# A change to a kernel

A Trainium2 kernel in Tile for eight cores. Each change is traced through the code before it is run; then its result is given, and at the end why.

## The inputs

From the reference program:

~~~python
kernel_name = 'mk_sandwich_d1_jaxref_r4_b49a8e'
~~~

The reference program's inputs, by name, type and shape, before any split over the cores:

~~~text
L0_attn_input_tensor: bfloat16 [8, 1024, 256]
L0_attn_Wx: bfloat16 [512, 256]
L0_attn_Wz: bfloat16 [512, 256]
L0_attn_conv_w: bfloat16 [512, 1, 4]
L0_attn_conv_b: bfloat16 [512]
L0_attn_Wb: bfloat16 [512, 512]
L0_attn_Wc: bfloat16 [512, 512]
L0_attn_Wdt: bfloat16 [8, 512]
L0_attn_b_dt: bfloat16 [8]
L0_attn_log_a: bfloat16 [8]
L0_attn_d_param: bfloat16 [8]
L0_attn_gn_w: bfloat16 [512]
L0_attn_gn_b: bfloat16 [512]
L0_attn_Wout: bfloat16 [256, 512]
L0_ffn_w1: bfloat16 [1024, 256]
L0_ffn_b1: bfloat16 [1024]
L0_ffn_w2: bfloat16 [256, 1024]
L0_ffn_b2: bfloat16 [256]
~~~

## The kernel

This version passes the check below.

~~~python
import ml_dtypes
import numpy as np
import concourse.bass as bass
from concourse import mybir
from concourse.libnrt import PhysicalAddress, logical_to_physical_core_id
from concourse.replica_groups import get_dma_mask_from_physical
AF = mybir.ActivationFunctionType
OP = mybir.AluOpType
BF = mybir.dt.bfloat16
F32 = mybir.dt.float32
EPS = 1e-5
P = 128
def input_shard_spec():
    return {"L0_attn_input_tensor": (("core_a", "core_b", "hbm"), None, None)}
def _bc(ap, n):
    return ap.unsqueeze(len(ap.shape)).to_broadcast([*ap.shape, n])
def kernel(tc, ins, outs):
    nc = tc.nc
    out = outs[0]
    pe, dve, act, pool = nc.tensor, nc.vector, nc.scalar, nc.gpsimd
    x_in = ins["L0_attn_input_tensor"]
    Wx, Wz, Wb, Wc = (ins["L0_attn_" + n] for n in ("Wx", "Wz", "Wb", "Wc"))
    Wdt, Wout = ins["L0_attn_Wdt"], ins["L0_attn_Wout"]
    w1, w2 = ins["L0_ffn_w1"], ins["L0_ffn_w2"]
    xt = x_in[0].rearrange("(t p) d -> p t d", p=P)
    ii = np.arange(P)
    bf = ml_dtypes.bfloat16
    cf32 = np.zeros((P, 4, P), np.float32)
    cf32[:, 0] = ii[:, None] <= ii[None, :]
    cf32[:, 1] = ii[:, None] > ii[None, :]
    cf32[:, 2] = np.eye(P)
    cf32[:, 3] = (ii[:, None] // 64 == ii[None, :] // 64) / 64.0
    d_cf32 = nc.inline_tensor(cf32, name="c_f32")
    d_ident = nc.inline_tensor(np.eye(P).astype(bf), name="c_ident")
    cen = (np.eye(256) - 1.0 / 256).reshape(2, P, 256).transpose(1, 0, 2)
    d_cen = nc.inline_tensor(np.ascontiguousarray(cen).astype(bf), name="c_cen")
    rr = np.zeros((47, 4, 8, P), np.float32)
    for hp in range(4):
        rr[hp:12:4, hp] = 1.0
    for i in range(32):
        rr[15 + i, :, :, i::32] = 1.0
    d_rhs = nc.inline_tensor(rr.reshape(47, 4096).astype(bf), name="c_rhs")
    ll = np.ones((35, 8, 4, P), np.float32)
    for i in range(32):
        for b in range(4):
            ll[3 + i, :, b] = np.where(ii > 32 * b + i, -30000.0, 0.0)
    d_lhs = nc.inline_tensor(ll.reshape(35, 4096).astype(bf), name="c_lhs")
    with (
        tc.sbuf_pool(name="const", bufs=1) as cp,
        tc.sbuf_pool(name="work", bufs=2) as wp,
        tc.psum_pool(name="psA", bufs=4) as psA,
        tc.psum_pool(name="psY", bufs=2) as psY,
        tc.psum_pool(name="psS", bufs=2) as psS,
        tc.tile_pool(name="dram", bufs=1, space=bass.MemoryType.DRAM) as dp,
    ):
        def st(shape, dt, name):
            return cp.tile(shape, dt, name=name)
        def after(a, b):
            tc.add_manual_dep(a.ins, b.ins.name, mybir.DependencyInfo(mybir.DependencyClass.NoSync, mybir.DependencyReason.DATA), reason="order")
            return a
        ET = mybir.EngineType
        ssd_cm = tc.sbuf_pool(name="ssd", bufs=1)
        sp = ssd_cm.__enter__()
        x = st([P, 8, 256], BF, "x")
        ident = st([P, P], BF, "ident")
        cen = st([P, 2, 256], BF, "cen")
        cf = st([P, 4, P], F32, "cf")
        cw = st([P, 4, 4], BF, "cw")
        cb = st([P, 4], BF, "cb")
        wdt_n = st([8, 512], BF, "wdt_n")
        won = st([P, 2, 512], BF, "won")
        dpar = st([P, 4], BF, "dpar")
        loga = st([P, 8], BF, "loga")
        bdt = st([P, 8], BF, "bdt")
        gnw = st([P, 4], BF, "gnw")
        gnb = st([P, 4], BF, "gnb")
        b1 = st([P, 8], BF, "b1")
        b2 = st([P, 256], BF, "b2")
        w2n = st([P, 2, 1024], BF, "w2n")
        for q in range(4):
            (nc.scalar if q % 2 else nc.sync).dma_start(out=x[:, 2 * q:2 * q + 2, :], in_=xt[:, 2 * q:2 * q + 2, :])
        nc.gpsimd.dma_start(out=ident[:], in_=d_ident[:, :])
        lnt = nc.scalar.preload_act_table_set("natural_log_exp_and_others")
        nc.gpsimd.dma_start(out=cw[:], in_=ins["L0_attn_conv_w"][:, :, :].rearrange("(c p) o k -> p c (o k)", p=P))
        nc.gpsimd.dma_start(out=cb[:], in_=ins["L0_attn_conv_b"][:].rearrange("(c p) -> p c", p=P))
        for hh in range(2):
            nc.gpsimd.dma_start(out=dpar[hh * 64:(hh + 1) * 64, :], in_=ins["L0_attn_d_param"][:].rearrange("(a b) -> b a", b=2)[hh:hh + 1, :].to_broadcast([64, 4]))
        nc.gpsimd.dma_start(out=wdt_n[:], in_=Wdt[:, :])
        def load_T(w, rows, cols, name, eng):
            t = st([P, cols // P, rows], BF, name)
            for k in range(cols // P):
                eng.dma_start_transpose(out=t[:, k, :], in_=w[:, k * P:(k + 1) * P])
            return t
        wxT = load_T(Wx, 512, 256, "wxT", nc.sync)
        wzT = load_T(Wz, 512, 256, "wzT", nc.sync)
        rhsD = sp.tile([P, 4, 8, P], BF, name="rhsD")
        lhsD = sp.tile([P, 8, 4, P], BF, name="lhsD")
        nc.sync.dma_start(out=cf[:], in_=d_cf32[:, :, :])
        nc.sync.dma_start(out=bdt[:], in_=ins["L0_attn_b_dt"][:].unsqueeze(0).to_broadcast([P, 8]))
        nc.sync.dma_start(out=loga[:], in_=ins["L0_attn_log_a"][:].unsqueeze(0).to_broadcast([P, 8]))
        wbT = load_T(Wb, 512, 512, "wbT", nc.sync)
        wcT = load_T(Wc, 512, 512, "wcT", nc.sync)
        w1T = load_T(w1, 1024, 256, "w1T", nc.sync)
        tri, ups, idf, blk = (cf[:, i, :] for i in range(4))
        zt = st([P, 512], BF, "zt")
        dve.memset(zt[:], 0.0)
        xp = st([P, 4, 1028], BF, "xp")
        dve.memset(xp[:, :, 0:4], 0.0)
        mhalf = st([P, 8], F32, "mhalf")
        pool.memset(mhalf[:], -0.5)
        ones_bf = st([P, P], BF, "ones_bf")
        onesf = st([P, P], F32, "onesf")
        def warm(n):
            psw = psS.tile([P, 512], F32, name="pss")
            for i in range(n):
                pe.matmul(psw[:], lhsT=zt[:, 0:P], rhs=zt[:], start=True, stop=True)
        warm(10)
        def rstd(o, v, s=1.0):
            if s == 1.0:
                pool.tensor_scalar(out=o, in0=v, scalar1=EPS, scalar2=None, op0=OP.add)
            else:
                pool.tensor_scalar(out=o, in0=v, scalar1=s, scalar2=EPS, op0=OP.mult, op1=OP.add)
            return pool.tensor_tensor(out=o, in0=o, in1=mhalf[:, 0:o.shape[-1]], op=OP.pow)
        def ln_stats(src, mv):
            bst = wp.tile([P, 6], F32, name="bst", bufs=4)
            dve.bn_stats(out=bst[:], in_=src)
            dve.bn_aggr(out=mv, in_=bst[:])
        xnT = st([P, 2, 1024], BF, "xnT")
        mv1 = st([P, 8, 2], F32, "mv1")
        rs1 = st([P, 8], F32, "rs1")
        xn = st([P, 8, 256], BF, "xn")
        cwf = st([P, 16], F32, "cwf")
        cbf = st([P, 4], F32, "cbf")
        dpf = st([P, 4], F32, "dpf")
        dg = st([P, 8, P], BF, "dg")
        dgd = st([P, 4, P], BF, "dgd")
        epst = st([P, 1], F32, "epst")
        dve.memset(epst[:], EPS)
        def ln1_stats(q):
            q2 = slice(2 * q, 2 * q + 2)
            bst = [wp.tile([P, 6], F32, name="bst", bufs=4) for _ in range(2)]
            for i in range(2):
                dve.bn_stats(out=bst[i][:], in_=x[:, 2 * q + i, :])
            for i in range(2):
                dve.bn_aggr(out=mv1[:, 2 * q + i, :], in_=bst[i][:])
            act.activation(out=rs1[:, q2], in_=mv1[:, q2, 1], func=AF.Ln, bias=epst[:])
            return act.activation(out=rs1[:, q2], in_=rs1[:, q2], func=AF.Exp, scale=-0.5)
        def ln1_apply(q):
            ps = psY.tile([P, 2, 256], BF, name="psy")
            for t in (2 * q, 2 * q + 1):
                a = dve.tensor_scalar(out=xn[:, t, :], in0=x[:, t, :], scalar1=mv1[:, t, 0:1], scalar2=rs1[:, t:t + 1], op0=OP.subtract, op1=OP.mult)
                for k in range(2):
                    pe.transpose(ps[:, k, (t % 2) * P:(t % 2 + 1) * P], xn[:, t, k * P:(k + 1) * P], ident[:])
            return a, act.copy(out=xnT[:, :, q * 256:(q + 1) * 256], in_=ps[:])
        with tc.manual_schedule(engines={ET.Activation, ET.DVE}):
            ln1_stats(0)
            ln1_stats(1)
            ln1_apply(0)
            warm(3)
            ln1_apply(1)
            warm(3)
            ln1_stats(2)
            ln1_stats(3)
            ln1_apply(2)
            xnl, xnc = ln1_apply(3)
        pool.tensor_copy(cwf[:], cw[:].rearrange("p a b -> p (a b)"))
        pool.tensor_copy(cbf[:], cb[:])
        for i in range(8):
            pool.tensor_scalar(out=dg[:, i, :], in0=ident[:], scalar1=cwf[:, i:i + 1], scalar2=None, op0=OP.mult)
        pool.memset(ones_bf[:], 1.0)
        pool.memset(onesf[:], 1.0)
        inv_p = st([P, P], BF, "inv_p")
        pool.memset(inv_p[:], 1.0 / P)
        sz = st([P, 4, 1024], BF, "sz")
        xc = st([P, 4, 1024], BF, "xc")
        def proj(wT, src, kk, m, n):
            ps = psA.tile([P, 512], F32, name="psa")
            for k in range(kk):
                pe.matmul(ps[:], lhsT=wT[:, k, m * P:(m + 1) * P], rhs=src[:, k, n * 512:(n + 1) * 512], start=k == 0, stop=k == kk - 1)
            return ps
        def conv_pe(m, n):
            ps = psA.tile([P, 512], F32, name="psa")
            for j in range(4):
                pe.matmul(ps[:], lhsT=dg[:, m * 4 + j, :], rhs=xp[:, m, 1 + j + n * 512:1 + j + (n + 1) * 512], start=j == 0, stop=j == 3)
            act.activation(out=xc[:, m, n * 512:(n + 1) * 512], in_=ps[:], func=AF.Silu, bias=cbf[:, m:m + 1])
        cvl = None
        def conv_dve(m, n):
            nonlocal cvl
            acc = wp.tile([P, 512], F32, name="cacc", bufs=4)
            for j in range(4):
                src = xp[:, m, 1 + j + n * 512:1 + j + (n + 1) * 512]
                w = cwf[:, m * 4 + j:m * 4 + j + 1]
                if j == 0:
                    dve.tensor_scalar(out=acc[:], in0=src, scalar1=w, scalar2=None, op0=OP.mult)
                else:
                    cvl = dve.scalar_tensor_tensor(out=acc[:], in0=src, scalar=w, in1=acc[:], op0=OP.mult, op1=OP.add)
            return act.activation(out=xc[:, m, n * 512:(n + 1) * 512], in_=acc[:], func=AF.Silu, bias=cbf[:, m:m + 1])
        for n in range(2):
            for m in (2, 3, 0, 1):
                ps = proj(wxT, xnT, 2, m, n)
                o = (act.copy if m < 2 or n else dve.tensor_copy)(out=xp[:, m, 4 + n * 512:4 + (n + 1) * 512], in_=ps[:])
                after(o, xnc if m < 2 or n else xnl)
                xpl = o
        after(nc.scalar.preload_act_table_set("silu_and_others"), xpl)
        for n in range(2):
            for m in range(2 - n):
                conv_pe(m, n)
            for m in (2, 3, 1)[:2 + n]:
                last = conv_dve(m, n)
        pool.tensor_copy(dpf[:], dpar[:])
        for i in range(4):
            dgl = pool.tensor_scalar(out=dgd[:, i, :], in0=ident[:], scalar1=dpf[:, i:i + 1], scalar2=None, op0=OP.mult)
        late = []
        for hh in range(2):
            late.append(nc.gpsimd.dma_start(out=rhsD[hh * 64:hh * 64 + 47, :, :, :].rearrange("p h c i -> p (h c i)"), in_=d_rhs[:, :]))
            late.append(nc.gpsimd.dma_start(out=lhsD[hh * 64 + 12:hh * 64 + 47, :, :, :].rearrange("p c b j -> p (c b j)"), in_=d_lhs[:, :]))
        late.append(nc.gpsimd.dma_start(out=w2n[:], in_=w2[:, :].rearrange("(t p) k -> p t k", p=P)))
        late.append(nc.gpsimd.dma_start(out=cen[:], in_=d_cen[:, :, :]))
        late.append(nc.gpsimd.dma_start(out=won[:], in_=Wout[:, :].rearrange("(t p) k -> p t k", p=P)))
        late.append(nc.gpsimd.dma_start(out=gnw[:], in_=ins["L0_attn_gn_w"][:].rearrange("(c p) -> p c", p=P)))
        late.append(nc.gpsimd.dma_start(out=gnb[:], in_=ins["L0_attn_gn_b"][:].rearrange("(c p) -> p c", p=P)))
        late.append(nc.gpsimd.dma_start(out=b1[:], in_=ins["L0_ffn_b1"][:].rearrange("(c p) -> p c", p=P)))
        late.append(nc.gpsimd.dma_start(out=b2[:], in_=ins["L0_ffn_b2"][:].unsqueeze(0).to_broadcast([P, 256])))
        for d in late:
            after(d, dgl)
        for n in range(2):
            for m in range(4):
                ps = proj(wzT, xnT, 2, m, n)
                zl = act.activation(out=sz[:, m, n * 512:(n + 1) * 512], in_=ps[:], func=AF.Silu)
        xtk = sp.tile([P, 8, 512], BF, name="xtk")
        bw = sp.tile([P, 8, 512], BF, name="bw")
        def tok_major(dst, src, m):
            nc.sync.dma_start_transpose(out=dst[:, :, m * P:(m + 1) * P], in_=src[:, m, :])
        for m in range(4):
            tok_major(xtk, xc, m)
        wdtT = st([P, 4, 8], BF, "wdtT")
        pst = psS.tile([P, 4, 8], BF, name="pss")
        for k in range(4):
            pe.transpose(pst[:, k, :], wdt_n[:, k * P:(k + 1) * P], ident[0:8, 0:8])
        after(dve.tensor_copy(wdtT[:], pst[:]), cvl)
        bT = st([P, 4, 1024], BF, "bT")
        cT = st([P, 4, 1024], BF, "cT")
        def b_unit(m, n, e):
            ps = proj(wbT, xc, 4, m, n)
            return (act.copy if e is act else e.tensor_copy)(out=bT[:, m, n * 512:(n + 1) * 512], in_=ps[:])
        b_unit(0, 0, act)
        for m in (1, 2):
            after(b_unit(m, 0, dve), cvl)
        psd = psS.tile([P, 64], F32, name="pss")
        for c in range(8):
            for k in range(4):
                pe.matmul(psd[:, c * 8:(c + 1) * 8], lhsT=xc[:, k, c * P:(c + 1) * P], rhs=wdtT[:, k, :], start=k == 0, stop=k == 3)
        w1s = st([P, 2, 1024], BF, "w1s")
        w2s = st([P, 8, 256], BF, "w2s")
        woc = st([P, 4, 256], BF, "woc")
        al2 = st([P, 2], F32, "al2")
        cm = st([P, 2, 256], BF, "cm")
        def wprep(i):
            if i < 4:
                k = i // 2
                if i % 2 == 0:
                    act.activation(out=w1s[:, k, :], in_=w1T[:, k, :], func=AF.Sign)
                else:
                    return dve.tensor_tensor(out=w1T[:, k, :], in0=w1T[:, k, :], in1=w1s[:, k, :], op=OP.mult)
            elif i < 6:
                k = i - 4
                act.activation(out=w2s[:, 4 * k:4 * k + 4, :].rearrange("p a b -> p (a b)"), in_=w2n[:, k, :], func=AF.Abs, accum_out=al2[:, k:k + 1])
            else:
                k = i - 6
                act.activation(out=w2n[:, k, :], in_=w2n[:, k, :], func=AF.Sign)
        dt_order = tc.manual_schedule(engines={ET.DVE, ET.Activation})
        dt_order.__enter__()
        lnx = after(nc.scalar.preload_act_table_set("natural_log_exp_and_others"), last)
        after(lnx, zl)
        dtr = st([P, 2, 4, 8], F32, "dtr")
        for b in range(2):
            dve.tensor_tensor(out=dtr[:, b].rearrange("p a c -> p c a"), in0=psd[:].rearrange("p (c a b) -> p c a b", b=2, a=4)[:, :, :, b],
                              in1=bdt[:].rearrange("p (a b) -> p a b", b=2)[:, :, b].unsqueeze(1).to_broadcast([P, 8, 4]), op=OP.add)
        dts = st([P, 64], F32, "dts")
        dtf = dtr[:].rearrange("p b a c -> p (b a c)")
        sab = st([P, 64], F32, "sab")
        dve.scalar_tensor_tensor(out=sab[:], in0=dtf, scalar=-1.0, in1=dtf, op0=OP.mult, op1=OP.min)
        after(act.activation(out=sab[:], in_=sab[:], func=AF.Exp), lnx)
        act.activation(out=sab[:], in_=sab[:], func=AF.Ln, bias=1.0)
        dve.scalar_tensor_tensor(out=dts[:], in0=dtf, scalar=0.0, in1=sab[:], op0=OP.max, op1=OP.add)
        ea = st([P, 2, 4], F32, "ea")
        fe = act.activation(out=ea[:], in_=loga[:].rearrange("p (a b) -> p b a", b=2), func=AF.Exp)
        after(fe, lnx)
        dA = st([P, 2, 64], F32, "dA")
        ldt = st([P, 64], F32, "ldt")
        dve.tensor_scalar(out=ldt[:], in0=dts[:], scalar1=1e-30, scalar2=None, op0=OP.max)
        act.activation(out=ldt[:], in_=ldt[:], func=AF.Ln)
        for s in range(2):
            dve.scalar_tensor_tensor(out=dA[:, s].rearrange("p (h c) -> p h c", c=8), in0=dts[:].rearrange("p (h c) -> p h c", c=8), scalar=(-1.0, 1.0)[s],
                                     in1=_bc(ea[:].rearrange("p a b -> p (a b)"), 8), op0=OP.mult, op1=OP.mult)
        b_unit(3, 0, dve)
        b_unit(0, 1, dve)
        wprep(4)
        wprep(5)
        psc = psS.tile([P, 4, P], F32, name="pss")
        pe.matmul(psc[0:64, 0, :], lhsT=dA[:, 0], rhs=tri, start=True, stop=True)
        pe.matmul(psc[0:64, 1, :], lhsT=dA[:, 1], rhs=tri, start=True, stop=False)
        pe.matmul(psc[0:64, 1, :], lhsT=ldt[:], rhs=idf, start=False, stop=True)
        pe.matmul(psc[:, 2, 0:64], lhsT=ups, rhs=dA[:, 0], start=True, stop=False)
        pe.matmul(psc[:, 2, 0:64], lhsT=idf, rhs=ldt[:], start=False, stop=True)
        pe.matmul(psc[:, 3, 0:64], lhsT=onesf[:], rhs=dA[:, 0], start=True, stop=True)
        ecum = st([64, P], BF, "ecum")
        act.activation(out=ecum[:], in_=psc[0:64, 0, :], func=AF.Exp)
        b_unit(1, 1, act)
        wprep(0)
        b_unit(2, 1, act)
        b_unit(3, 1, act)
        wprep(2)
        escr = dp.tile([2, 4096], BF, name="escr")
        E = st([P, 4, 1024], BF, "E")
        spl = st([64, 3, P], BF, "spl")
        spn = st([64, 3, 4, P], BF, "spn")
        rem = st([64, 2, P], F32, "rem")
        def split(o, v, rm):
            n = o.shape[2] if len(o.shape) == 4 else 0
            w = (lambda a: a.unsqueeze(1).to_broadcast([64, n, P])) if n else (lambda a: a)
            f = (lambda r: o[:, r, 0]) if n else (lambda r: o[:, r])
            dve.tensor_copy(o[:, 0], w(v))
            dve.tensor_tensor(out=rm, in0=v, in1=f(0), op=OP.subtract)
            dve.tensor_copy(o[:, 1], w(rm))
            dve.tensor_tensor(out=rm, in0=rm, in1=f(1), op=OP.subtract)
            return dve.tensor_copy(o[:, 2], w(rm))
        split(spl[:], psc[0:64, 0, :], rem[:, 0])
        spe = split(spn[:], psc[0:64, 1, :], rem[:, 1])
        tok_major(bw, bT, 0)
        nc.sync.dma_start(out=escr[:].rearrange("b (h i) -> (b h) i", i=P), in_=ecum[:])
        wdec = st([P, 2, 4, 8], F32, "wdec")
        act.activation(out=wdec[:].rearrange("p b a c -> p (b a c)"), in_=psc[:, 2, 0:64], func=AF.Exp)
        cdec = st([P, 2, 4, 8], F32, "cdec")
        act.activation(out=cdec[:].rearrange("p b a c -> p (b a c)"), in_=psc[:, 3, 0:64], func=AF.Exp)
        rhs2 = rhsD[:].rearrange("(a q) h c i -> q a (h c i)", a=2)
        for r in range(3):
            nc.gpsimd.dma_start(out=rhs2[12 + r], in_=spl[:, r, :])
        for m in (1, 2):
            tok_major(bw, bT, m)
        for hh in range(2):
            for r in range(3):
                (nc.sync if hh else nc.gpsimd).dma_start(out=lhsD[hh * 64 + 4 * r:hh * 64 + 4 * r + 4, :, :, :].rearrange("p c b j -> p c (b j)"), in_=spn[hh * 32:(hh + 1) * 32, r, :, :].rearrange("p b j -> p (b j)"))
        tok_major(bw, bT, 3)
        for n in range(2):
            for hh in range(2):
                nc.sync.dma_start(out=E[hh * 64:(hh + 1) * 64, :, n * 512:(n + 1) * 512], in_=escr[hh:hh + 1, :].rearrange("o (a t) -> o a t", a=4)[:, :, n * 512:(n + 1) * 512].to_broadcast([64, 4, 512]))
        cdh = st([P, 4, 8], F32, "cdh")
        for hh in range(2):
            pool.tensor_copy(cdh[hh * 64:(hh + 1) * 64, :, :], cdec[hh * 64:(hh + 1) * 64, hh, :, :])
        dt_order.__exit__(None, None, None)
        def centre_wo():
            for j in range(2):
                ps = psA.tile([P, 2, 256], F32, name="psa")
                for i in range(2):
                    k = 2 * j + i
                    for d in range(2):
                        pe.matmul(ps[:, i, :], lhsT=won[:, d, k * P:(k + 1) * P], rhs=cen[:, d, :], start=d == 0, stop=d == 1)
                wop.append(ps)
        wop = []
        def woc_out(j, e):
            (dve.tensor_copy if e is dve else act.copy)(out=woc[:, 2 * j:2 * j + 2, :], in_=wop[j][:])
        ct = E
        def b_weight(c, e, behind=None):
            for b in range(2):
                v = bw[:, c, :].rearrange("p (a b q) -> p a b q", b=2, q=64)[:, :, b]
                o = e.tensor_tensor(out=v, in0=v, in1=_bc(wdec[:, b, :, c], 64), op=OP.mult)
                if behind is not None:
                    after(o, behind)
            return o
        def ct_part(m, n, e):
            ns = slice(n * 512, (n + 1) * 512)
            return e.tensor_tensor(out=ct[:, m, ns], in0=cT[:, m, ns], in1=E[:, m, ns], op=OP.mult)
        y = xp[:, :, 4:1028]
        ysz = st([P, 4, 1024], BF, "ysz")
        yst = st([P, 3, 4, 6], F32, "yst")
        ys3 = st([P, 2, 4], F32, "ys3")
        def decay(c):
            if c > 7:
                return None
            pd = [psA.tile([P, 4, P], F32, name="psa") for g in range(2)]
            for g in range(2):
                for b in range(4):
                    for j in range(2):
                        hs, js = slice(g * 64, g * 64 + 47), slice(j * 64, (j + 1) * 64)
                        pe.matmul(pd[g][js, :, 32 * b:32 * b + 32], lhsT=lhsD[hs, c, b, js], rhs=rhsD[hs, :, c, 32 * b:32 * b + 32], start=True, stop=True)
            ls = []
            for g in range(2):
                l = wp.tile([P, 4, P], BF, name="L", bufs=6)
                act.activation(out=l[:], in_=pd[g][:], func=AF.Exp)
                ls.append(l)
            return ls
        def scores(c):
            if c > 7:
                return None
            cs = slice(c * P, (c + 1) * P)
            ps = [psA.tile([P, 4, P], F32, name="psa") for g in range(2)]
            for g in range(2):
                for hp in range(4):
                    for j in range(2):
                        hs, js = slice(g * 64, (g + 1) * 64), slice(c * P + j * 64, c * P + (j + 1) * 64)
                        pe.matmul(ps[g][j * 64:(j + 1) * 64, hp, :], lhsT=bT[hs, hp, js], rhs=cT[hs, hp, cs], start=True, stop=True)
            return ps
        def masked(ps, ls):
            if ps is None:
                return None
            Ms = []
            for g in range(2):
                m = wp.tile([P, 4, P], BF, name="M", bufs=4)
                dve.tensor_tensor(out=m[:], in0=ps[g][:], in1=ls[g][:], op=OP.mult)
                Ms.append(m)
            return Ms
        def state_in(c):
            if c > 6:
                return None
            pss = psS.tile([P, 4, 64], F32, name="pss")
            for hp in range(4):
                for hh in range(2):
                    hq = slice(hp * P + hh * 64, hp * P + (hh + 1) * 64)
                    pe.matmul(pss[hh * 64:(hh + 1) * 64, hp, :], lhsT=bw[:, c, hq], rhs=xtk[:, c, hq], start=True, stop=True)
            return pss
        b1f = st([P, 8], F32, "b1f")
        b2s = st([P, 1], F32, "b2s")
        b2c = st([P, 256], BF, "b2c")
        pool.tensor_copy(b1f[:], b1[:])
        order = tc.manual_schedule(engines={ET.PE, ET.DVE, ET.Activation})
        order.__enter__()
        def al_ops():
            dve.tensor_reduce(out=b2s[:], in_=b2[:], op=OP.add, axis=mybir.AxisListType.X)
            dve.tensor_scalar(out=b2s[:], in0=b2s[:], scalar1=1.0 / 256, scalar2=None, op0=OP.mult)
            dve.tensor_scalar(out=b2c[:], in0=b2[:], scalar1=b2s[:], scalar2=None, op0=OP.subtract)
            for k in range(2):
                dve.tensor_scalar(out=al2[:, k:k + 1], in0=al2[:, k:k + 1], scalar1=1.0 / 1024, scalar2=None, op0=OP.mult)
            for k in range(2):
                dve.tensor_scalar(out=cm[:, k, :], in0=cen[:, k, :], scalar1=al2[:, k:k + 1], scalar2=None, op0=OP.mult)
        Ls = {}
        for i in range(8):
            m, n = i % 4, i // 4
            ps = proj(wcT, xc, 4, m, n)
            (dve.tensor_copy if n == 0 and m % 2 else act.copy)(out=cT[:, m, n * 512:(n + 1) * 512], in_=ps[:])
            if i == 0:
                wprep(6)
                after(wprep(1), spe)
            elif i == 1:
                wprep(7)
                wprep(3)
            elif i == 2:
                al_ops()
            elif i == 3:
                L0 = decay(0)
            elif i == 4:
                ps0 = scores(0)
                b_weight(0, pool)
                bl = b_weight(1, pool)
                ctl = after(ct_part(0, 0, pool), bl)
                b_weight(2, pool, ctl)
                M = masked(ps0, L0)
            elif i == 5:
                Ls[1] = decay(1)
                for m in range(1, 4):
                    ct_part(m, 0, dve)
            elif i == 6:
                psn = scores(1)
                ct_part(0, 1, dve)
                ct_part(1, 1, dve)
            elif i == 7:
                Ls[2] = decay(2)
        S = None
        def gate_y(t, behind):
            ts = slice(t * P, (t + 1) * P)
            after(pool.tensor_tensor(out=ysz[:, :, ts], in0=y[:, :, ts], in1=sz[:, :, ts], op=OP.mult), behind)
        for c in range(8):
            cs = slice(c * P, (c + 1) * P)
            pss = state_in(c)
            Mn = masked(psn, Ls.get(c + 1))
            if c < 7:
                Sn = wp.tile([P, 4, 64], BF, name="Sn", bufs=3)
                if S is None:
                    dve.tensor_copy(Sn[:], pss[:])
                else:
                    tmp = wp.tile([P, 4, 64], F32, name="stmp")
                    stl = pool.tensor_tensor(out=tmp[:], in0=S[:], in1=_bc(cdh[:, :, c], 64), op=OP.mult)
                    after(stl, ctl)
                    dve.tensor_tensor(out=Sn[:], in0=tmp[:], in1=pss[:], op=OP.add)
                if c == 6:
                    for t in range(2):
                        gate_y(t, stl)
            if c == 0:
                ct_part(2, 1, dve)
                ct_part(3, 1, dve)
            if c == 7:
                warm(3)
            if 0 < c < 5:
                b_weight(c + 2, pool, stl)
            psy = psY.tile([P, 4, P], F32, name="psy")
            ya = [psy[:, hp, :] for hp in range(4)]
            if c == 7:
                ps7 = psS.tile([P, P], F32, name="pss")
                ya[3] = ps7[:]
            for hp in range(4):
                for hh in range(2):
                    hq = slice(hp * P + hh * 64, hp * P + (hh + 1) * 64)
                    pe.matmul(ya[hp][hh * 64:(hh + 1) * 64], lhsT=xtk[:, c, hq], rhs=M[hh][:, hp, :], start=hp == 0 or c == 7 and hp == 3, stop=False)
            for hp in range(4):
                for hh in range(2):
                    hs = slice(hh * 64, (hh + 1) * 64)
                    pe.matmul(ya[hp][hs], lhsT=dgd[hs, hp, hs], rhs=xc[hs, hp, cs], start=False, stop=S is None and hp == 3)
            if S is not None:
                for hp in range(4):
                    for hh in range(2):
                        hs = slice(hh * 64, (hh + 1) * 64)
                        pe.matmul(ya[hp][hs], lhsT=S[hs, hp, :], rhs=ct[hs, hp, cs], start=False, stop=hp == 3 or c == 7 and hp == 2)
            Ls[c + 3], psn = decay(c + 3), scores(c + 2)
            M = Mn
            if c < 7:
                S = Sn
            if c < 7:
                act.copy(out=y[:, :, cs], in_=psy[:])
            bns = {2: [(0, 0), (3, 0)], 3: [(1, 0), (2, 0)], 5: [(0, 1), (1, 1), (3, 1)], 6: [(2, 1)], 7: [(0, 2), (1, 2), (2, 2), (3, 2), (0, 3), (1, 3), (2, 3), (3, 3)]}
            for hp, a in bns.get(c, ()):
                lo, hi = ((0, 256), (256, 640), (640, 896), (896, 1024))[a]
                src = ya[hp] if a == 3 else y[:, hp, lo:hi]
                if hp < 3:
                    dve.bn_stats(out=yst[:, hp, a, :], in_=src)
                else:
                    jk = wp.tile([P, 512], BF, name="jk")
                    act.activation(out=jk[:, 0:hi - lo], in_=src, func=AF.Copy, scale=1.0 / 1024, accum_out=ys3[:, 0, a:a + 1])
                    act.activation(out=jk[:, 0:hi - lo], in_=src, func=AF.Square, scale=1.0 / 32, accum_out=ys3[:, 1, a:a + 1])
        act.copy(out=y[:, 3, cs], in_=ya[3])
        act.copy(out=y[:, 0:3, cs], in_=psy[:, 0:3, :])
        centre_wo()
        woc_out(0, act)
        gmv = st([P, 4, 2], F32, "gmv")
        for hp in range(3):
            dve.bn_aggr(out=gmv[:, hp, :], in_=yst[:, hp, :, :].rearrange("p a b -> p (a b)"))
        dve.tensor_reduce(out=gmv[:, 3, :], in_=ys3[:], op=OP.add, axis=mybir.AxisListType.X)
        gms = st([P, 4], F32, "gms")
        gmq = st([P, 4], F32, "gmq")
        gmg = st([P, 4], F32, "gmg")
        mve = st([P, 8], F32, "mve")
        pool.tensor_scalar(out=mve[:], in0=mv1[:, :, 1], scalar1=EPS, scalar2=None, op0=OP.add)
        dve.tensor_tensor(out=gms[:, 0:3], in0=gmv[:, 0:3, 0], in1=gmv[:, 0:3, 0], op=OP.mult)
        w2p = []
        def w2_scaled(j):
            ps = (psA if j < 2 else psY).tile([P, 2, 256], F32, name="psa" if j < 2 else "psy")
            for i in range(2):
                k = 2 * j + i
                for d in range(2):
                    pe.matmul(ps[:, i, :], lhsT=w2n[:, d, k * P:(k + 1) * P], rhs=cm[:, d, :], start=d == 0, stop=d == 1)
            w2p.append(ps)
        def w2_out(j, e, a=0, b=2):
            (dve.tensor_copy if e is dve else act.copy)(out=w2s[:, 2 * j + a:2 * j + b, :], in_=w2p[j][:, a:b, :])
        w2_scaled(0)
        psg = psS.tile([P, 4, 2], F32, name="pss")
        pe.matmul(psg[:], lhsT=blk, rhs=gmv[:], start=True, stop=False)
        pe.matmul(psg[:, 0:3, 1], lhsT=blk, rhs=gms[:, 0:3], start=False, stop=True)
        act.activation(out=gmq[:], in_=psg[:, :, 0], func=AF.Square)
        woc_out(1, dve)
        w2_out(0, act)
        for j in range(1, 4):
            w2_scaled(j)
        psa1 = psS.tile([P, 8], F32, name="pss")
        for m in range(8):
            for k in range(2):
                pe.matmul(psa1[:, m:m + 1], lhsT=w1T[:, k, m * P:(m + 1) * P], rhs=ones_bf[:, 0:1], start=k == 0, stop=k == 1)
        gvar = st([P, 4], F32, "gvar")
        dve.tensor_tensor(out=gvar[:], in0=psg[:, :, 1], in1=gmq[:], op=OP.subtract)
        dve.tensor_scalar(out=gvar[:], in0=gvar[:], scalar1=0.0, scalar2=EPS, op0=OP.max, op1=OP.add)
        dve.tensor_tensor(out=gmg[:], in0=psg[:, :, 0], in1=gnw[:], op=OP.mult)
        w2_out(1, dve, 0, 1)
        act.activation(out=gvar[:], in_=gvar[:], func=AF.Ln)
        act.activation(out=gvar[:], in_=gvar[:], func=AF.Exp, scale=-0.5)
        w2_out(1, act, 1, 2)
        gsc = st([P, 4], F32, "gsc")
        gbi = st([P, 4], F32, "gbi")
        wg = st([P, 4, 256], BF, "wg")
        wbi = st([P, 4, 256], BF, "wbi")
        dve.tensor_tensor(out=gsc[:], in0=gvar[:], in1=gnw[:], op=OP.mult)
        dve.tensor_tensor(out=gms[:], in0=gvar[:], in1=gmg[:], op=OP.mult)
        def scaled_wo(o, k, sc, e):
            if e is act:
                act.activation(out=o[:, k, :], in_=woc[:, k, :], func=AF.Copy, scale=sc[:, k:k + 1])
            else:
                e.tensor_scalar(out=o[:, k, :], in0=woc[:, k, :], scalar1=sc[:, k:k + 1], scalar2=None, op0=OP.mult)
        scaled_wo(wg, 0, gsc, dve)
        scaled_wo(wg, 2, gsc, act)
        dve.tensor_tensor(out=gbi[:], in0=gnb[:], in1=gms[:], op=OP.subtract)
        scaled_wo(wg, 1, gsc, dve)
        scaled_wo(wg, 3, gsc, act)
        for k in range(3):
            scaled_wo(wbi, k, gbi, dve)
        scaled_wo(wbi, 3, gbi, act)
        al1 = st([P, 8], F32, "al1")
        ssd_cm.__exit__(None, None, None)
        ffn_cm = tc.sbuf_pool(name="ffn", bufs=1, reuse_waits="tile")
        fp = ffn_cm.__enter__()
        x1 = st([P, 8, 256], BF, "x1")
        x2T = xn[:].rearrange("p (a t) d -> p a (t d)", a=2)
        hT = st([P, 8, 1024], BF, "hT")
        yo = xnT[:].rearrange("p a (t d) -> p (a t) d", d=256)
        sq2 = st([P, 8], F32, "sq2")
        rs2 = st([P, 8], F32, "rs2")
        sq3 = st([P, 8], F32, "sq3")
        rs3 = st([P, 8], F32, "rs3")
        mv4 = st([P, 8, 2], F32, "mv4")
        rs4 = st([P, 8], F32, "rs4")
        ot = out[0].rearrange("(t p) d -> p t d", p=P)
        def rstd_act(o, v, s):
            act.activation(out=o, in_=v, func=AF.Ln, bias=epst[:], scale=s)
            act.activation(out=o, in_=o, func=AF.Exp, scale=-0.5)
        def sq_sum(src, o, **kw):
            jk = wp.tile([P, 256], BF, name="jq", bufs=4)
            return act.activation(out=jk[:, 0:256], in_=src, func=AF.Square, accum_out=o, **kw)
        ap = {}
        def yn_k(q, k, e):
            qs = slice(q * 256, (q + 1) * 256)
            if e is act:
                act.activation(out=ysz[:, k, qs], in_=y[:, k, qs], func=AF.Identity, scale=gsc[:, k:k + 1], bias=gbi[:, k:k + 1])
            else:
                return e.tensor_scalar(out=ysz[:, k, qs], in0=y[:, k, qs], scalar1=gsc[:, k:k + 1], scalar2=gbi[:, k:k + 1], op0=OP.mult, op1=OP.add)
        def gate(t, n, e=dve):
            ts = slice(t * P, (t + n) * P)
            return e.tensor_tensor(out=ysz[:, :, ts], in0=ysz[:, :, ts], in1=sz[:, :, ts], op=OP.mult)
        def mm(t):
            q, i = t // 2, t % 2
            if q == 0:
                ap[t] = psA.tile([P, 256], F32, name="psa")[:]
            elif i == 0:
                a = (psA if q < 2 else psY).tile([P, 2, 256], F32, name="psa" if q < 2 else "psy")
                ap[t], ap[t + 1] = a[:, 0, :], a[:, 1, :]
            for k in range(4):
                pe.matmul(ap[t], lhsT=ysz[:, k, t * P:(t + 1) * P], rhs=woc[:, k, :], start=k == 0, stop=k == 3)
        def mm_first():
            ts = [slice(i * P, (i + 1) * P) for i in range(2)]
            ap[0], ap[1] = (psA.tile([P, 256], F32, name="psa")[:] for i in range(2))
            for k0 in (0, 2):
                for i in range(2):
                    for k in (k0, k0 + 1):
                        pe.matmul(ap[i], lhsT=ysz[:, k, ts[i]], rhs=wg[:, k, :], start=k == 0, stop=False)
            for i in range(2):
                for k in range(4):
                    pe.matmul(ap[i], lhsT=sz[:, k, ts[i]], rhs=wbi[:, k, :], start=False, stop=k == 3)
        cov = st([P, 8], F32, "cov")
        x2s, pts = {}, {}
        def ln2(t):
            sq_sum(ap[t], sq2[:, t:t + 1], scale=1.0 / 16)
        def covar(t):
            jk = wp.tile([P, 256], BF, name="jt", bufs=2)
            dve.tensor_tensor_reduce(out=jk[:], in0=ap[t], in1=x[:, t, :], scale=2.0 / 256, scalar=0.0, op0=OP.mult, op1=OP.add, accum_out=cov[:, t:t + 1])
        def var3(q):
            for t in (2 * q, 2 * q + 1):
                dve.scalar_tensor_tensor(out=sq3[:, t:t + 1], in0=sq2[:, t:t + 1], scalar=rs2[:, t:t + 1], in1=cov[:, t:t + 1], op0=OP.mult, op1=OP.add)
            for t in (2 * q, 2 * q + 1):
                dve.scalar_tensor_tensor(out=sq3[:, t:t + 1], in0=sq3[:, t:t + 1], scalar=rs2[:, t:t + 1], in1=mve[:, t:t + 1], op0=OP.mult, op1=OP.add)
        def rs(o, v, q):
            q2 = slice(2 * q, 2 * q + 2)
            return rstd(o[:, q2], v[:, q2])
        def rs3_of(q):
            o = rs3[:, 2 * q:2 * q + 2]
            return pool.tensor_tensor(out=o, in0=sq3[:, 2 * q:2 * q + 2], in1=mhalf[:, 0:2], op=OP.pow)
        def res1(t):
            dve.scalar_tensor_tensor(out=x1[:, t, :], in0=ap[t], scalar=rs2[:, t:t + 1], in1=x[:, t, :], op0=OP.mult, op1=OP.add)
        def x2_dve(t):
            q, i = t // 2, t % 2
            if i == 0:
                x2s[q] = wp.tile([P, 2, 256], BF, name="x2", bufs=3)
            dve.tensor_scalar(out=x2s[q][:, i, :], in0=x1[:, t, :], scalar1=mv1[:, t, 0:1], scalar2=rs3[:, t:t + 1], op0=OP.subtract, op1=OP.mult)
        def x2_pe(t):
            q, i = t // 2, t % 2
            if q not in pts:
                pts[q] = psY.tile([P, 2, 256], BF, name="psy")
            for k in range(2):
                pe.transpose(pts[q][:, k, i * P:(i + 1) * P], x2s[q][:, i, k * P:(k + 1) * P], ident[:])
        def x2_tile(t):
            x2_dve(t)
            x2_pe(t)
        def x2_out(q):
            dve.tensor_copy(x2T[:, :, q * 256:(q + 1) * 256], pts[q][:])
        def ffn_first(m, q):
            ps = psY.tile([P, 256], F32, name="psy") if (m, q) == (3, 0) else psA.tile([P, 256], F32, name="psa")
            for k in range(2):
                pe.matmul(ps[:], lhsT=w1s[:, k, m * P:(m + 1) * P], rhs=x2T[:, k, q * 256:(q + 1) * 256], start=k == 0, stop=k == 1)
            return act.activation(out=hT[:, m, q * 256:(q + 1) * 256], in_=ps[:], func=AF.Gelu, scale=al1[:, m:m + 1], bias=b1f[:, m:m + 1])
        def ffn_bias(a, n):
            pe.matmul(a, lhsT=inv_p[:], rhs=b2c[:].unsqueeze(1).to_broadcast([P, n, 256]) if n > 1 else b2c[:], start=True, stop=False)
        def ffn_second(a, t, m, stop):
            pe.matmul(a, lhsT=hT[:, m, t * P:(t + 1) * P], rhs=w2s[:, m, :], start=False, stop=stop)
        def residual(a, t):
            dve.scalar_tensor_tensor(out=yo[:, t, :], in0=a, scalar=rs4[:, t:t + 1], in1=x1[:, t, :], op0=OP.mult, op1=OP.add)
        acc = {}
        def open_acc(q):
            if q not in acc:
                if q < 3:
                    a = psS.tile([P, 2, 256], F32, name="pss")
                    ffn_bias(a[:], 2)
                    acc[q] = [a[:, 0, :], a[:, 1, :]]
                else:
                    a, b = psS.tile([P, 256], F32, name="pss"), psY.tile([P, 256], F32, name="psy")
                    ffn_bias(a[:], 1)
                    ffn_bias(b[:], 1)
                    acc[q] = [a[:], b[:]]
        def second(q, m):
            open_acc(q)
            for i in range(2 if q < 3 else 1):
                ffn_second(acc[q][i], 2 * q + i, m, m == 7 and (i == 1 or q == 3))
        done = []
        def step(s):
            if s < 32:
                ge = ffn_first(s % 8, s // 8)
                if s == 31:
                    after(nc.scalar.preload_act_table_set("natural_log_exp_and_others"), ge)
            while len(done) < (s - 2 if s < 14 else {26: 24, 27: 25, 28: 26, 29: 27, 30: 27, 31: 28}.get(s, s - 1)):
                q, m = len(done) // 8, len(done) % 8
                second(q, m)
                done.append(m)
        def norm(t):
            ln_stats(acc[t // 2][t % 2], mv4[:, t, :])
            rstd(rs4[:, t:t + 1], mv4[:, t, 1:2])
        def res2(q):
            for i in range(2):
                residual(acc[q][i], 2 * q + i)
        def gather(tiles):
            p0 = tiles[0]
            land = fp.tile([P, 8, len(tiles), 256], BF, name=f"land{p0}")
            with tc.collective(replica_groups=[list(range(8))], shared_outs=[land[:]], sems=len(tiles), stream=str(p0)) as cc:
                for arm in tc.SwitchCoreId([ET.Pool, ET.SP]):
                    lg = int(arm.logical)
                    r = lg % 8
                    def phys(k):
                        return logical_to_physical_core_id(k, arm.node_id_4)
                    if r:
                        tgt = PhysicalAddress.from_phys(phys(lg - r), node_id=arm.node_id_4)
                        mask = get_dma_mask_from_physical(phys(lg), phys(lg - r))
                        for t in tiles:
                            cc.remote_dma(land[:, r, t - p0, :], yo[:, t, :], remote_sem=cc.sems[t - p0], pid=tgt.pnc, routing_id=tgt.rid, dma_engine_mask=mask)
                    else:
                        cc.wait_entry_barrier(synchronizes=[land[:]])
                        n = sum(bin(get_dma_mask_from_physical(phys(lg + k), phys(lg))).count("1") for k in range(1, 8))
                        for t in tiles:
                            for u in {4: (4, 5), 5: (), 6: (6, 7), 7: ()}.get(t, (t,)):
                                nc.sync.dma_start(out=ot[:, u, :], in_=yo[:, u, :])
                            cc.wait_inc(cc.sems[t - p0], n, acquire=[land[:, :, t - p0, :]])
                            nc.sync.dma_start(out=out[1:8, :, :].rearrange("k (t p) d -> p k t d", p=P)[:, :, t, :], in_=land[:, 1:8, t - p0, :])
        for k in range(4):
            yn_k(2, k, pool)
        gate(4, 1, pool)
        gate(5, 1, pool)
        dve.tensor_scalar(out=al1[:], in0=psa1[:], scalar1=1.0 / 256, scalar2=None, op0=OP.mult)
        mm_first()
        for k in range(2):
            yn_k(1, k, dve)
            yn_k(1, 2 + k, act)
        w2_out(2, dve)
        gate(2, 1)
        gate(3, 1)
        mm(2)
        mm(3)
        open_acc(0)
        open_acc(1)
        ln2(0)
        ln2(1)
        rstd_act(rs2[:, 0:2], sq2[:, 0:2], 1.0)
        w2_out(3, act)
        covar(0)
        covar(1)
        for t in range(2):
            dve.scalar_tensor_tensor(out=sq3[:, t:t + 1], in0=sq2[:, t:t + 1], scalar=rs2[:, t:t + 1], in1=cov[:, t:t + 1], op0=OP.mult, op1=OP.add)
        for t in range(2):
            act.activation(out=rs3[:, t:t + 1], in_=sq3[:, t:t + 1], func=AF.Ln, scale=rs2[:, t:t + 1], bias=mve[:, t:t + 1])
        for t in range(2):
            act.activation(out=rs3[:, t:t + 1], in_=rs3[:, t:t + 1], func=AF.Exp, scale=-0.5)
        ln2(2)
        ln2(3)
        pts[0] = psY.tile([P, 2, 256], BF, name="psy")
        mm(4)
        r1 = rs(rs2, sq2, 1)
        gl = nc.scalar.preload_act_table_set("gelu_and_others")
        res1(0)
        res1(1)
        x2_tile(0)
        x2_tile(1)
        mm(5)
        x2_out(0)
        covar(2)
        covar(3)
        def pool_yn(behind):
            for k in range(3):
                after(yn_k(3, k, pool), behind)
        between = {
            0: lambda: (var3(1), pool_yn(rs3_of(1)), res1(2), res1(3)),
            4: lambda: ln2(4),
            5: lambda: (x2_dve(2), x2_dve(3), ln2(5), yn_k(3, 3, pool), rs(rs2, sq2, 2)),
            6: lambda: (x2_pe(2), x2_pe(3), x2_out(1), covar(4), covar(5), gate(6, 2), var3(2), rs3_of(2), res1(4), res1(5)),
            11: lambda: (norm(0), norm(1), x2_dve(4), x2_dve(5)),
            12: lambda: (mm(6), mm(7), ln2(6), ln2(7), rs(rs2, sq2, 3)),
            13: lambda: (x2_pe(4), x2_pe(5), x2_out(2), covar(6), covar(7), residual(acc[0][0], 0), var3(3), rs3_of(3), residual(acc[0][1], 1), res1(6), res1(7), gather(range(0, 2))),
            20: lambda: (norm(2), x2_dve(6), x2_dve(7), norm(3)),
            21: lambda: (x2_pe(6), x2_pe(7), residual(acc[1][0], 2), x2_out(3)),
            22: lambda: (residual(acc[1][1], 3), gather(range(2, 4))),
            25: lambda: (norm(4), norm(5)),
            26: lambda: res2(2),
        }
        for s in range(32):
            step(s)
            if s in between:
                between[s]()
        for m, ks in ((4, (0, 1)), (5, (2, 3)), (6, (4,)), (7, (5, 6, 7))):
            ffn_second(acc[3][0], 6, m, m == 7)
            for k in ks:
                ffn_second(acc[3][1], 7, k, k == 7)
        for i in range(2):
            ln_stats(acc[3][i], mv4[:, 6 + i, :])
        for t in (6, 7):
            rstd_act(rs4[:, t:t + 1], mv4[:, t, 1:2], 1.0)
            residual(acc[3][t - 6], t)
        order.__exit__(None, None, None)
        gather(range(4, 8))
        ffn_cm.__exit__(None, None, None)
~~~

## The check

Each version is built for the chip and then run in the instruction-level simulator with its race detector on. The run must end, and the outputs must be finite and agree with the reference within bounds. A version can fail by a data race, a semaphore race, a deadlock, NaN or inf, wrong values, a read of memory that it has not written, or a refusal by the build. The simulator fills memory that was never written with NaN and refuses most reads of bytes that still belong to an earlier tile. Tile gives a tile its slot at its first write; tiles of one tag take their slots in the order in which the code first writes them, while other ready work may be reordered; a deadlock over slots is found when the kernel is built.

## Change 1, to the kernel above

~~~diff
--- before.py
+++ after.py
@@ -453,7 +453,7 @@
                 b_weight(0, pool)
                 bl = b_weight(1, pool)
                 ctl = after(ct_part(0, 0, pool), bl)
-                b_weight(2, pool, ctl)
+                bl = b_weight(2, pool, ctl)
                 M = masked(ps0, L0)
             elif i == 5:
                 Ls[1] = decay(1)
@@ -465,6 +465,7 @@
                 ct_part(1, 1, dve)
             elif i == 7:
                 Ls[2] = decay(2)
+                ctl = after(ct_part(2, 1, pool), bl)
         S = None
         def gate_y(t, behind):
             ts = slice(t * P, (t + 1) * P)
@@ -486,7 +487,6 @@
                     for t in range(2):
                         gate_y(t, stl)
             if c == 0:
-                ct_part(2, 1, dve)
                 ct_part(3, 1, dve)
             if c == 7:
                 warm(3)
~~~

### Trace

1. The diff, hunk by hunk.
   - Hunk 1: at `i == 4`, `bl` is rebound to the return of `b_weight(2, pool, ctl)`.
   - Hunk 2: at `i == 7`, a new `ctl = after(ct_part(2, 1, pool), bl)`. It reads `cT[:, 2, 512:1024]` and `E[:, 2, 512:1024]`, writes `ct` (which is `E`) in place, and rebinds `ctl`.
   - Hunk 3: at `c == 0`, the DVE `ct_part(2, 1, dve)` is removed. No shape, tag, PSUM bank or pool size changes.

2. Names. In `ctl = after(ct_part(0, 0, pool), bl)`, `bl` is still `b_weight(1)`, because the rebinding stands one line later. The argument `ctl` in `b_weight(2, pool, ctl)` is the old one. `b_weight` ends in `return o`, the b=1 multiply, so the new `bl` is an instruction. `after` returns `a`, so `ctl` is one too. The code sits in the body of `kernel`, not in a nested function, so no scoping fault arises.

3. Operand legality. The Trainium skill's PSUM page says GpSimd cannot touch PSUM. `cT` and `E` both come from `st([P, 4, 1024], BF, ...)`, which is `cp`, an SBUF pool. The slice is [128, 512] bf16 with all operands on partitions 0 to 127. `ct_part(0, 0, pool)` has the same form, and the ALU operation is the same multiply into bf16.

4. Are the inputs written before the new read? For i=6, m = 2 and n = 1; the expression `n == 0 and m % 2` is false, so `act.copy` writes `cT[:, 2, 512:1024]`. That is traced one trip before i=7. `E` at n=1 comes from two DMAs, one per half of the partitions, traced before the loop. Both producers run on other processors than Pool, so Tile generates the waits from tile accesses. The bytes exist and carry the right name.

5. Who reads the result? `rhs=ct[hs, hp, cs]` with hp=2 reaches columns 512 and up from c=4 (512:640) to c=7 (896:1024). At c=1, columns 128:256 come from `ct_part(2, 0, dve)` at i=5, untouched. The write at i=7 is traced before all of c=4..7, so the read-after-write edge from Pool to PE exists. `ct_part(3, 1, dve)` writes another m. Parts (0,1) and (1,1) stay on DVE at i=6, so all eight parts are still produced exactly once.

6. Can the extra edges form a cycle? The Pool chain becomes `b_weight(1)`, part (0,0), `b_weight(2)`, part (2,1), then `stl` of c=1, `b_weight(3)`, `stl` of c=2, and so on. c=0 has `S is None`, so the first `stl` is at c=1. Every edge points to an instruction traced earlier, and each `after` names an earlier instruction.

7. Could an ordered engine wait on Pool while Pool waits on it? At c=1 the DVE add `Sn = tmp + pss` waits for `stl`, which now waits for part (2,1). That one needs the ACT copy of i=6 and the `E` DMAs. The ACT copy needs only `proj(wcT, ...)` on PE, and in PE and ACT trace order both lie before c=0. The `E` DMAs are already needed by `ct_part(0, 1, dve)` at i=6, ahead of c=1 in DVE order. `b_weight(2)` needs `bw` and `wdec`, from before `order`. Nothing upstream depends on a later Pool instruction, so this closes.

8. Slots. `stmp` (2 bufs), `Sn` (3), `M` (4), `L` (6) and the PSUM tags keep their first writes in the same order. `ct_part` allocates nothing. At c=0 DVE merely runs `ct_part(3, 1, dve)` straight after `dve.tensor_copy(Sn[:], pss[:])`; the two do not touch the same bytes.

9. Does the edge kind leave a hole? `after` adds NoSync, which orders issue only. The GPSIMD page of the Trainium skill warns that consecutive Pool instructions do not order the Q7 cores across partitions. Part (2,1) shares no bytes with `b_weight(2)` or with `stl`: `bw`, `ct` and `tmp` are separate tiles, and each multiply stays within its own partitions. No data relies on the NoSync edge.

10. Port sharing. Under the SBUF page of the Trainium skill, a DVE operation with two SBUF inputs and a Pool operation that reads SBUF block each other for a whole instruction. That costs time; the lock is released when the instruction ends.

11. Weighing. The riskiest new access is Pool's in-place write of `E[:, 2, 512:1024]`, read by PE from c=4. It is closed by the tracked accesses on `ct`/`cT`, with the ACT copy at i=6 ahead and the matmuls behind. No fault was found; the forecast is that the version passes.

Verdict before the run: it passes the check (chance of passing: 95 in 100).

### Result

The version passed the check.

## Why change 1 passed

A near version read memory that it had not written, or went out of bounds:

~~~text
concourse.bass_interp.WorkerFailure: Worker process crashed during simulation: 1 (exit code 1), 2 (exit code 1), 3 (exit code 1), 4 (exit code 1), 5 (exit code 1), 6 (exit code 1), 7 (exit code 1), 8 (exit code 1)
Worker 1 raised RuntimeError: Attempt to read data for sbuf tensor cT_429 (id: 64) accessed memory that's uninitialized
(The other workers' errors are in this exception's `raised`, and on stderr.)
~~~

From that version to this one:

~~~diff
--- before.py
+++ after.py
@@ -454,5 +454,5 @@
                 bl = b_weight(1, pool)
                 ctl = after(ct_part(0, 0, pool), bl)
-                ctl = after(ct_part(2, 1, pool), b_weight(2, pool, ctl))
+                bl = b_weight(2, pool, ctl)
                 M = masked(ps0, L0)
             elif i == 5:
@@ -466,4 +466,5 @@
             elif i == 7:
                 Ls[2] = decay(2)
+                ctl = after(ct_part(2, 1, pool), bl)
         S = None
         def gate_y(t, behind):
~~~

The place most easily broken is when the moved multiply is traced relative to the writer of `cT[:, 2, 512:1024]`. That writer is the `act.copy` of the `wcT` loop at i=6 (m=2, n=1). In this version `ctl = after(ct_part(2, 1, pool), bl)` stands under `elif i == 7`, one trip after that copy, so Tile records a read after the write and makes Pool wait. `E` at n=1 is filled by DMAs traced before the loop.

The near version had `ctl = after(ct_part(2, 1, pool), b_weight(2, pool, ctl))` at i=4. By then only (0,0) to (3,0) and (0,1) of `cT` had been written. No write of (2,1) preceded the read, so no edge to it existed. The message printed for worker 1 fits this: `cT_429` read uninitialized. All eight workers crashed; the other seven messages are not printed.

The rule comes from the code and from Tile's tracking of dependences through accesses already traced: an earlier-traced read does not wait for a later-traced write. The readers of `ct` with hp=2 from c=4 are traced after the multiply and wait for it.

The trace in hindsight. The forecast was right. Step 4 decided it: the copy at i=6 is traced one trip before the read at i=7, which is exactly what the near version lacked. These points of steps 5 to 7 recount correctly: columns 512 and up are first read at c=4, all eight parts are still produced once, and each `after` names an earlier instruction. Step 6 overstates its chain: no edge puts `stl` of c=2 behind `b_weight(3)`, since `after(stl, ctl)` names only `ctl` and `b_weight(c + 2, pool, stl)` hangs behind the `stl` of its own trip. An edge that is absent cannot close a cycle, so the step's conclusion stands. The pass settles the doubts of steps 6 and 7 about a cycle. The port-blocking time in step 10 and the Q7 point of step 9 on a chip are not run.

To carry over. When an elementwise operation is moved to another engine and earlier in a loop that fills its operand slice by slice, work out which trip writes that exact slice and check that the new read is traced after it.
